# A change to a kernel

A Trainium2 kernel in raw Bass. Each change is traced through the code before it is run; then its result is given, and at the end why.

## The inputs

From the reference program:

~~~python
kernel_name = 'mk_seq_preln_d2_jaxref_r8_32ae03'
~~~

The reference program's inputs, by name, type and shape:

~~~text
L0_attn_x: float32 [8, 256, 256]
L0_attn_W: float32 [256, 256]
L0_attn_g1: float32 [16]
L0_attn_g2: float32 [16]
L0_attn_g3: float32 [16]
L0_ffn_gate_w: float32 [4, 256]
L0_ffn_w1: float32 [4, 512, 256]
L0_ffn_w3: float32 [4, 512, 256]
L0_ffn_w2: float32 [4, 256, 512]
L0_ffn_sw1: float32 [256, 256]
L0_ffn_sw3: float32 [256, 256]
L0_ffn_sw2: float32 [256, 256]
L1_attn_Wk: float32 [256, 256]
L1_attn_Wv: float32 [256, 256]
L1_attn_Wr: float32 [256, 256]
L1_attn_Wo: float32 [256, 256]
L1_attn_tm_k: float32 [1, 1, 256]
L1_attn_tm_v: float32 [1, 1, 256]
L1_attn_tm_r: float32 [1, 1, 256]
L1_attn_time_decay: float32 [256]
L1_attn_time_first: float32 [256]
L1_attn_ln_g: float32 [256]
L1_attn_ln_b: float32 [256]
L1_ffn_gate_w: float32 [8, 256]
L1_ffn_gate_b: float32 [8]
L1_ffn_w1: float32 [8, 512, 256]
L1_ffn_b1: float32 [8, 512]
L1_ffn_w2: float32 [8, 256, 256]
L1_ffn_b2: float32 [8, 256]
~~~

## The kernel

This version passes the check below. Parts that the changes do not touch are left out, as marked.

~~~python
from contextlib import ExitStack, contextmanager
import numpy as np
import concourse.bass as bass
from concourse import mybir
ALU = mybir.AluOpType
ACT = mybir.ActivationFunctionType
F32 = mybir.dt.float32
F32R = mybir.dt.float32r
AX_X = mybir.AxisListType.X
P = 128
B, T, D = 8, 256, 256
TOK = B * T
NT = TOK // P
KB = D // P
S = T // P
NH, DH = 16, 16
# ... lines 17 to 21 left out
def at_least(eng, semaphore, value):
    if not (isinstance(value, int) and value <= 0):
        eng.wait_ge(semaphore, value)
# ... lines 25 to 29 left out
        last = pe.matmul(out, lhs(a, k), rhs(c, k), start=(n == 0), stop=(n == len(steps) - 1))
# ... lines 31 to 33 left out
def shared_memory(nc, ctx):
    m = Names()
    sb = lambda name, shape, dt=F32: ctx.enter_context(nc.sbuf_tensor(name, shape, dt))
    m.x_res = sb("x_res", [P, NT, D])
    m.ident = sb("ident", [P, P])
    m.bn6 = sb("bn6", [P, NT, 6])
    m.mv = sb("mv", [P, NT, 2])
    m.var_eps = sb("var_eps", [P, NT])
    m.rstd = sb("rstd", [P, NT])
# ... lines 43 to 51 left out
    m.banks = ctx.enter_context(nc.psum_tensor("banks", [P, 8, 512], F32))
    return m
def attention_phase(nc, m, A, ctx, k, first_inputs):
    SMALL_BOUND = 60.0
    NQ, QH = 4, 4
# ... lines 57 to 59 left out
    sb = lambda name, shape, dt=F32: ctx.enter_context(nc.sbuf_tensor(f"a_{name}", shape, dt))
    sem = lambda name: nc.alloc_semaphore(f"a_{name}")
# ... lines 62 to 72 left out
    xn = sb("xn", [P, S, D])
    xt, wt_x, sq = sb("xt", [P, KB, T]), sb("wt_x", [P, 2, KB, T]), sb("sq", [P, KB, T])
# ... lines 75 to 84 left out
    (x_rest, wt_here, g_here, w_here, id_zero, id_ready, half_ready, upper_ready, iota_done,
     prep, gq_ready, col_ready, xn_ready, xt_in, xt_ready, wt_in, wt_ready, ms_in, ms_ready, rr_found, rr_ready, rr_in,
     u_ready, v_in, v_ready, q_first, q_ready, s_ready, max_found, max_ready, exp_done, turned_in, turned_ready, sum_done, rs_done,
     vr_ready, av_done, outt_ready, yraw_in, ytmp_done, ytok_done, yt_in, yt_ready, proj_in, x1_done, bn_done, aggr_done,
     eps_done, rstd_done, row_done, mean_done, w_ready) = (
        sem(n) for n in
        "x_rest wt_here g_here w_here id_zero id_ready half_ready upper_ready iota_done "
        "prep gq_ready col_ready xn_ready xt_in xt_ready wt_in wt_ready ms_in ms_ready rr_found rr_ready rr_in "
        "u_ready v_in v_ready q_first q_ready s_ready max_found max_ready exp_done turned_in turned_ready sum_done rs_done "
        "vr_ready av_done outt_ready yraw_in ytmp_done ytok_done yt_in yt_ready proj_in x1_done bn_done aggr_done "
# ... lines 95 to 100 stand in the diff
    scores = m.banks[:, 4:8, :].rearrange("p i (s t) -> p i s t", s=S)
    halves = lambda b: range(KB) if b == 0 else (None,)
    whole = lambda b: b + 2 if b >= 0 else 0
    reached = lambda b, k: whole(b) if k is None else k + 1
    by_head = lambda tile, z: tile[:, z].rearrange("p (s k i e) r d -> p k e s i r d", s=S, k=KB, i=QH)
    def schedule(w):
# ... lines 107 to 138 left out
        for b in range(B):
            for p in range(NQ):
# ... lines 141 to 176 left out
                if p == 3:
                    if b > 0:
                        w.copy_y(b - 1)
                        w.project(b - 1)
                    if b + 3 < B:
                        w.turn_x(b + 3)
# ... lines 183 to 193 stand in the diff
        w.stats(B - 1)
    def either(eng, work):
        eng.wait_ge(gq_ready, 1)
# ... lines 197 to 201 left out
    class Work:
# ... lines 203 to 225 left out
        def take_out(self, n): pass
        def rows(self, n): pass
        def collect(self, n): pass
        def turn_y(self, b): pass
        def copy_y(self, b): pass
# ... lines 231 to 236 stand in the diff
        x_tiles = A["L0_attn_x"].rearrange("(t p) d -> p t d", p=P)
        sp.dma_start(m.x_res[:, 0:S, :], x_tiles[:, 0:S, :]).then_inc(x_first[0], 16)
        for g, name in ((g1, "L0_attn_g1"), (g2, "L0_attn_g2")):
            sp.dma_start(g[:], A[name].rearrange("(o d) -> o d", o=1).broadcast_to([P, DH])).then_inc(g_here, 16)
        sp.dma_start(wt[:], A["L0_attn_WT"].rearrange("(k p) n -> p k n", p=P)).then_inc(wt_here, 16)
        sp.dma_start(m.x_res[:, S:2 * S, :], x_tiles[:, S:2 * S, :]).then_inc(x_first[1], 16)
        sp.dma_start(g_cols[:], A["L0_attn_g_cols"]).then_inc(w_here, 16)
        sp.dma_start(m.x_res[:, 2 * S:NT, :], x_tiles[:, 2 * S:NT, :]).then_inc(x_rest, 16)
        sp.dma_start(w_stage[:], A["L0_attn_W"].rearrange("(k p) n -> p k n", p=P)).then_inc(w_here, 16)
        sp.wait_ge(x_rest, 16)
        sp.wait_ge(w_here, 32)
        w13_lo, w2_lo = k.weights[1]
        rows_first = lambda name: first_inputs[name].rearrange("(k p) n -> p k n", p=P)
        e_first = lambda name, j: first_inputs[name].rearrange("e (k p) n -> p e k n", p=P)[:, :, j, :]
        for t, name in ((k.gate, "gateT"), (k.s13, "s13T"), (k.s2, "s2T")):
            sp.dma_start(t[:], rows_first(name)).then_inc(first_here, 16)
        for kb in range(KB):
# ... lines 254 to 260 stand in the diff
            def turn_x(self, b):
                pe.wait_ge(xn_ready, b + 1)
                at_least(pe, ms_ready, b)
                for k in range(KB):
                    for s in range(S):
                        last = pe.transpose(early[:, (k * S + s) * P:(k * S + s + 1) * P],
                                            xn[:, s, k * P:(k + 1) * P], m.ident[:])
                last.then_inc(xt_in, 1)
            def heads(self, b, c):
                pe.wait_ge(xt_ready, b + 1)
# ... lines 271 to 275 left out
            def mean_sq(self, b):
                pe.wait_ge(wt_ready, b + 1)
                for s in range(S):
                    for k in range(KB):
                        at = s * NH + k * NH // KB
# ... lines 281 to 283 left out
            def spread(self, b, half):
# ... lines 285 to 287 left out
                for k in range(KB) if half is None else (half,):
                    for s in range(S):
                        at = s * NH + k * NH // KB
# ... lines 291 to 300 left out
            def score(self, n):
# ... lines 302 to 309 left out
                for s in range(S):
                    for i in range(QH):
                        rows = slice(32 * i, 32 * i + 32)
# ... lines 313 to 315 left out
            def turn_e(self, n):
                if self.maxima:
                    pe.wait_ge(exp_done, 2 * n + 2)
# ... lines 319 to 340 left out
            def rows(self, n):
                pe.wait_ge(outt_ready, n + 1)
                for s in range(S):
                    last = pe.transpose(yraw(n)[:, s * P:(s + 1) * P], outt[:, n % 2, s * P:(s + 1) * P], m.ident[:])
                last.then_inc(yraw_in, 1)
            def turn_y(self, b):
                pe.wait_ge(ytok_done, NQ * b + NQ)
                pe.wait_ge(v_ready, min(b + 3, B))
                for k in range(KB):
                    for s in range(S):
                        last = pe.transpose(own[:, (k * S + s) * P:(k * S + s + 1) * P],
                                            ytok[:, b % 2, s, k * P:(k + 1) * P], m.ident[:])
                last.then_inc(yt_in, 1)
            def project(self, b):
                pe.wait_ge(yt_ready, b + 1)
                if b == 0:
                    pe.wait_ge(w_ready, 1)
                for s in range(S):
                    for k in range(KB):
# ... lines 360 to 365 stand in the diff
        either(pe, PE)
    @block.scalar
    def _(act):
        class Act(Work):
            def copy_x(self, b):
                act.wait_ge(xt_in, b + 1)
                at_least(act, wt_in, b)
                act.activation(xt[:].rearrange("p k t -> p (k t)"), early, ACT.Copy).then_inc(xt_ready, 1)
            def copy_w(self, b):
# ... lines 375 to 378 left out
                act.activation(wt_x[:, b % 2].rearrange("p k t -> p (k t)"), early, ACT.Copy).then_inc(wt_ready, 1)
# ... lines 380 to 389 left out
            def exps(self, n):
# ... lines 391 to 399 left out
                if self.maxima:
# ... lines 401 to 403 left out
                    last.then_inc(exp_done, 1)
                else:
                    act.activation(ebuf[:, n % 3, 0:SUMS_ON_DVE, :],
                                   scores[:, 0:SUMS_ON_DVE // S].rearrange("p i s t -> p (i s) t"),
                                   ACT.Exp).then_inc(exp_done, 1)
                for j in range(SUMS_ON_DVE, NB):
                    last = exp(j, True)
                last.then_inc(exp_done, 1)
            def turn_e(self, n):
                if self.maxima:
                    act.wait_ge(turned_in, n + 1)
                    at_least(act, av_done, n)
                    act.activation(turned[:], scores.rearrange("p i s t -> p (i s) t"), ACT.Copy).then_inc(turned_ready, 1)
            def take_out(self, n):
                act.wait_ge(av_done, n + 1)
                at_least(act, yraw_in, n - 1)
                act.activation(outt[:, n % 2, :], av(n), ACT.Copy).then_inc(outt_ready, 1)
            def copy_y(self, b):
# ... lines 422 to 427 stand in the diff
    def _(dve):
        class Dve(Work):
            def __init__(self, maxima):
# ... lines 431 to 438 left out
            def aggregate(self, b):
# ... lines 440 to 449 left out
                dve.tensor_scalar(m.var_eps[:, two], m.mv[:, two, 1], LN_EPS, None, ALU.add).then_inc(eps_done, 1)
# ... lines 451 to 453 left out
            def columns(self):
# ... lines 455 to 462 left out
                dve.tensor_tensor(gq_of[:, 0:1], gq_col[:], gq_of[:, 1:2], ALU.subtract).then_inc(col_ready, 1)
# ... lines 464 to 473 left out
            def root(self, b):
                dve.wait_ge(ms_in, b + 1)
                at_least(dve, rr_found, whole(b - 1))
                dve.tensor_scalar(ms_eps[:], early[:, 0:S * NH], RMS_EPS, None, ALU.add).then_inc(ms_ready, 1)
# ... lines 478 to 520 left out
            def collect(self, n):
                b, p = n // NQ, n % NQ
                k, e = p // 2, p % 2
                dve.wait_ge(yraw_in, n + 1)
                at_least(dve, ytok_done, n)
                raw = yraw(n).rearrange("p (s i r d) -> p s i r d", s=S, i=QH, r=2)
                r = rs[:, b % 2, NB * p:NB * p + NB].rearrange("p (i s) -> p s i", s=S)
                dve.tensor_tensor(ytmp[:], raw[:, :, :, 0, :], r.unsqueeze(3).broadcast_to([P, S, QH, DH]),
                                  ALU.mult).then_inc(ytmp_done, 1)
                dve.wait_ge(ytmp_done, n + 1)
                if p == 0:
                    at_least(dve, yt_in, b - 1)
                out = ytok[:, b % 2].rearrange("p s (k i e d) -> p k e s i d", k=KB, i=QH, e=2)[:, k, e]
                dve.tensor_tensor(out, raw[:, :, :, 1, :], ytmp[:], ALU.add).then_inc(ytok_done, 1)
            def add(self, b, half):
                if half is None:
                    dve.wait_ge(proj_in, S * b + S)
                    two = m.x_res[:, S * b:S * b + S, :]
                    dve.tensor_tensor(two, two, own.rearrange("p (s c) -> p s c", s=S), ALU.add).then_inc(x1_done, 1)
                else:
                    dve.wait_ge(proj_in, S * b + S)
                    one = m.x_res[:, S * b + half, :]
                    dve.tensor_tensor(one, one, own[:, half * D:(half + 1) * D], ALU.add).then_inc(x1_done, 1)
# ... lines 544 to 564 left out
    def _(pool):
        class Pool(Work):
            def deviations(self, two):
                pool.tensor_tensor(m.rstd[:, two], m.var_eps[:, two], m.neg_half[:, two], ALU.pow).then_inc(rstd_done, 1)
            def norm(self, b):
# ... lines 570 to 572 left out
                pool.wait_ge(rstd_done, min(b + 1, 4))
# ... lines 574 to 578 left out
                last.then_inc(xn_ready, 1)
# ... lines 580 to 585 left out
            def root(self, b):
                pool.wait_ge(ms_ready, b + 1)
                for half in halves(b):
# ... lines 589 to 595 left out
                    else:
                        for s in range(S):
                            at = slice(s * NH + half * NH // KB, s * NH + (half + 1) * NH // KB)
                            wide = pool.tensor_copy(rr_wide[:, at, :], rr[:, at].unsqueeze(2).broadcast_to([P, NH // KB, DH]))
                        wide.then_inc(rr_ready, 1)
            def make_q(self, b, half):
                if b == 0:
                    return
                pool.wait_ge(u_ready, whole(b))
                at_least(pool, s_ready, NQ * (b - 1))
                for e in range(2):
# ... lines 607 to 612 stand in the diff
        pool.affine_select(out=m.ident[:], in_=m.ident[:], compare_op=ALU.not_equal, fill=1.0, base=0,
                           pattern=[[-1, P]], channel_multiplier=1).then_inc(id_ready, 1)
        pool.memset(m.ones[:], 1.0).then_inc(upper_ready, 1)
        pool.wait_ge(upper_ready, 1)
# ... lines 617 to 627 left out
        pool.affine_select(out=sixteenth[:], in_=sixteenth[:], compare_op=ALU.is_ge, fill=0.0, base=0,
                           pattern=[[-DH, 8]], channel_multiplier=1).then_inc(mean_done, 1)
        pool.wait_ge(mean_done, 1)
        pool.affine_select(out=mean_of[:], in_=sixteenth[:], compare_op=ALU.is_ge, fill=0.0, base=DH - 1,
# ... lines 632 to 637 stand in the diff
        self.gated = gated
        self.slope = slope
        self.lin_bias = lin_bias
        self.tiles = 2 * NT + experts - 1
        self.hb = hidden // P
# ... lines 643 to 648 stand in the diff
    k.slot_of = sb("slot_of", [P, v.tiles], mybir.dt.uint32)
    k.expert_of = sb("expert_of", [P, v.tiles], mybir.dt.int32)
    if v.lin_bias:
        k.b1, k.b2 = sb("b1", [P, v.experts, 2 * v.hidden]), sb("b2", [P, v.experts, D], F32R)
        k.gate, k.gate_b = sb("gate", [P, KB, v.experts]), sb("gate_b", [P, v.experts])
    k.xn_dram = nc.dram_tensor(f"{v.tag}_xn", [TOK + 1, D], F32).ap()
    k.y_dram = nc.dram_tensor(f"{v.tag}_y", [2 * TOK + v.tiles * P, D], F32).ap()
    return k
def weight_part(nc, v, part, ctx, side):
    sb = lambda name, shape: ctx.enter_context(nc.sbuf_tensor(f"{v.tag}_{name}", shape, F32R, side=side))
    return ([sb(f"w13_{part}{kb}", [P, v.experts, 2 * v.hidden]) for kb in range(KB)],
            [sb(f"w2_{part}{hb}", [P, v.experts, D]) for hb in range(v.hb)])
def weight_units(v, k):
    AT_ONCE = 1024
    parts = []
    for his, los in zip(*k.weights):
        for hi, lo in zip(his, los):
            step = AT_ONCE // hi.shape[2]
# ... lines 667 to 669 left out
    def take_low(dve, n):
        hi, lo = parts[n]
        dve.wait_ge(k.hi_done, n + 1)
        dve.tensor_tensor(lo, f32(lo), f32(hi), ALU.subtract).then_inc(k.lo_done, 1)
    k.take_low = take_low
    return parts, take_low
class Ranking:
    def __init__(self, nc, m, v, k, ctx):
        E, NTL = v.experts, v.tiles
        I32, F16 = mybir.dt.int32, mybir.dt.float16
        sb = lambda name, shape, dt=F32: ctx.enter_context(nc.sbuf_tensor(f"{v.tag}k_{name}", shape, dt))
        sem = lambda name: nc.alloc_semaphore(f"{v.tag}k_{name}")
# ... lines 682 to 685 left out
        self.count_of, self.before, self.upto_here, self.full, self.rank, self.picked = (
            sb(n, [P, E, NT]) for n in ("count", "before", "upto_here", "full", "rank", "picked"))
# ... lines 688 to 697 left out
        (self.step, self.exponentials_done, self.picks, self.ranked, self.rows_ready, self.counted, self.named, self.planed,
         self.zeros_ready, self.tiles_known, self.first_plane, self.numbered) = (
            sem(n) for n in "step exponentials_done picks ranked rows_ready counted named planed "
# ... lines 701 to 705 left out
    def lay_out(self, act):
        act.activation(self.token[:], self.m.token[:], ACT.Copy).then_inc(self.numbered, 1)
        act.activation(self.numbers[:], self.m.count_up[:].unsqueeze(2).broadcast_to([P, P, 2 * NT]),
                       ACT.Copy).then_inc(self.numbered, 1)
# ... lines 710 to 713 left out
    def negate(self, act):
        act.wait_ge(self.tiles_known, 1)
        act.activation(self.tile_plane[:], self.tile_oh[:, :, 0:NT], ACT.Copy, scale=-1.0).then_inc(self.first_plane, 1)
# ... lines 717 to 734 left out
class RankSteps:
    def __init__(self, rank, dve):
        self.k, self.m, self.v, self.t, self.dve, self.done = rank.k, rank.m, rank.v, rank, dve, 0
        E = rank.v.experts
# ... lines 739 to 757 left out
    def pair(self):
# ... lines 759 to 761 left out
        dve.tensor_tensor(t.eq[:], self.k.logits[:], self.over_e(t.mx[:, 0, :]), ALU.subtract).then_inc(t.picks, 1)
# ... lines 763 to 797 left out
    def experts(self):
        t, dve, then, E, NTL = self.t, self.dve, self.then, self.v.experts, self.v.tiles
# ... lines 800 to 806 left out
    def rows(self):
        t, dve, then, k = self.t, self.dve, self.then, self.k
        dve.wait_ge(t.named, 1)
        then(dve.tensor_scalar(k.token_of[:], t.named_psum, float(TOK), None, ALU.add))
        then(dve.scalar_tensor_tensor(out=t.unused[:], in0=t.named_psum, scalar=0.0, in1=t.neg_spare[:],
                                      op0=ALU.is_equal, op1=ALU.mult))
        dve.wait_ge(t.planed, 1)
        then(dve.scalar_tensor_tensor(out=t.unused[:], in0=t.plane_psum, scalar=float(TOK), in1=t.unused[:],
                                      op0=ALU.mult, op1=ALU.subtract))
        then(dve.scalar_tensor_tensor(out=k.slot_of[:], in0=t.unused[:], scalar=2.0 * TOK, in1=t.named_psum,
                                      op0=ALU.add, op1=ALU.add))
        k.rows_known = (t.step, self.done)
# ... lines 819 to 827 left out
def first_front(nc, m, v, k, ctx, block):
    E, HS = v.experts, k.shared_hidden
    HSB = HS // P
# ... lines 831 to 843 stand in the diff
    glu = lambda c: m.banks[:, 3 + 2 * (c % 2), :]
    lin = lambda c: m.banks[:, 4 + 2 * (c % 2), :]
    result = m.banks[:, 7, :]
    @block.sync
# ... lines 848 to 855 stand in the diff
    def _(pool):
        pool.memset(spare[:], 0.0).then_inc(spare_zero, 1)
        rank.clear(pool)
# ... lines 859 to 880 stand in the diff
                    col = j * HS + hb * P
                    for kb in range(KB):
                        last = pe.matmul(bank[:, hb * S * P:(hb + 1) * S * P], k.s13[:, kb, col:col + P], xt[:, c, kb, :],
                                         start=(kb == 0), stop=(kb == KB - 1))
            last.then_inc(up_done, 1)
        def down(c):
            pe.wait_ge(h_done, c + 1)
            at_least(pe, added, c)
            for s in range(S):
                for hb in range(HSB):
# ... lines 891 to 921 stand in the diff
        def tanh(c):
            act.wait_ge(up_done, c + 1)
# ... lines 924 to 953 stand in the diff
        for c in range(5, B):
            tanh(c)
    @block.vector
    def _(dve):
        def norm(b):
            for t in range(S * b, S * b + S):
                last = dve.tensor_scalar(xn[:, t, :], m.x_res[:, t, :], m.mv[:, t, 0:1], m.rstd[:, t:t + 1],
                                         ALU.subtract, ALU.mult)
            last.then_inc(xn_ready, 1)
# ... lines 963 to 968 left out
            dve.scalar_tensor_tensor(out=h[:, c % 2], in0=s1[:, c % 2], scalar=0.5, in1=lin(c), op0=ALU.mult,
                                     op1=ALU.mult).then_inc(h_done, 1)
        def add(c):
# ... lines 972 to 998 stand in the diff
        steps.positions()
        gated(4)
        add(3)
# ... lines 1002 to 1004 left out
        steps.experts()
        steps.rows()
# ... lines 1007 to 1014 left out
def second_front(nc, m, v, k, ctx, block):
    E = v.experts
    sem = lambda name: nc.alloc_semaphore(f"{v.tag}r_{name}")
    logits_ready = sem("logits_ready")
    k.stored, k.hi_done, k.lo_done = None, sem("hi_done"), sem("lo_done")
    rank = Ranking(nc, m, v, k, ctx)
    parts, take_low = weight_units(v, k)
    AT_ROWS, BEFORE_LIST = 2, 2
    down_parts = parts[k.up_parts:]
    down_high, down_left, down_low, neg_zero, neg_ready = (
        sem(n) for n in "down_high down_left down_low neg_zero neg_ready".split())
# ... lines 1026 to 1028 left out
    left = lambda n: (m.banks[:, 4:6, :] if n == 1 else m.banks[:, 6:8, :]).rearrange("p b n -> p (b n)")
    @block.gpsimd
    def _(pool):
# ... lines 1032 to 1037 left out
    def _(pe):
# ... lines 1039 to 1055 left out
    def _(act):
        def take_high(n):
            hi, lo = parts[n]
            act.activation(hi, f32(lo), ACT.Copy).then_inc(k.hi_done, 1)
        def down_to_high(n):
            hi, lo = down_parts[n]
            act.activation(hi, f32(lo), ACT.Copy).then_inc(down_high, 1)
        def down_to_low(n):
            act.wait_ge(down_left, n + 1)
            act.activation(down_parts[n][1].rearrange("p e n -> p (e n)"), left(n), ACT.Copy).then_inc(down_low, 1)
# ... lines 1066 to 1083 left out
    def _(dve):
# ... lines 1085 to 1101 left out
def expert_phase(nc, m, v, k, ctx, block, A, r):
    HB, NTL, HID = v.hb, v.tiles, v.hidden
    GB, YB, SCATTER_LAG = 6, 8, 3
    sb = lambda name, shape, dt=F32: ctx.enter_context(nc.sbuf_tensor(f"{v.tag}x_{name}", shape, dt))
    sem = lambda name: nc.alloc_semaphore(f"{v.tag}x_{name}")
# ... lines 1107 to 1148 left out
    def _(pool):
# ... lines 1150 to 1173 left out
    if r:
        @block.sync
        def _(sp):
# ... lines 1177 to 1186 left out
    def _(pe):
        class PE:
# ... lines 1189 to 1197 left out
            def up(self, t):
                e = bass.ds(self.expert[t], 1)
                pe.wait_ge(xth, t + 1)
                pe.wait_ge(xtl, t + 1)
                at_least(pe, up_read, t - 1)
                if t == 0:
                    pe.wait_ge(k.hi_done, k.up_parts)
                    pe.wait_ge(k.lo_done, k.up_parts)
                xt = (xt_hi, xt_lo)
                for u in range(U):
                    out, cols = up_banks(t)[:, u * 512:(u + 1) * 512], slice(u * 512, (u + 1) * 512)
                    steps = [(kb, c, a) for kb in range(KB) for c in range(2) for a in range(2 - c)]
                    for i, (kb, c, a) in enumerate(steps):
                        last = pe.matmul(out, xt[a][:, t % 2, kb * P:(kb + 1) * P], k.weights[c][0][kb][:, e, cols],
                                         start=(i == 0), stop=(i == len(steps) - 1))
                last.then_inc(up_done, 1)
# ... lines 1214 to 1222 left out
            def down(self, t):
                e = bass.ds(self.expert.pop(t), 1)
                pe.wait_ge(hth, t + 1)
                pe.wait_ge(htl, t + 1)
                at_least(pe, y_done, t + 1 - len(y_banks))
                ht = (ht_hi, ht_lo)
                if v.lin_bias:
                    pe.matmul(y_psum(t), m.ones_r[:], k.b2[:, e, :], start=True, stop=False)
                steps = [(hb, c, a) for hb in range(HB) for c in range(2) for a in range(2 - c)]
                for i, (hb, c, a) in enumerate(steps):
                    last = pe.matmul(y_psum(t), ht[a][:, t % 2, hb * P:(hb + 1) * P], k.weights[c][1][hb][:, e, :],
                                     start=(i == 0 and not v.lin_bias), stop=(i == len(steps) - 1))
                last.then_inc(down_done, 1)
# ... lines 1236 to 1238 left out
    def _(act):
        class Act:
# ... lines 1241 to 1253 left out
            def up(self, t):
                if t == 0 or not v.lin_bias:
                    self.tanh(t)
# ... lines 1257 to 1262 left out
            def down(self, t):
                act.wait_ge(down_done, t + 1)
                at_least(act, scattered[t % YB], 16 * (t // YB))
                act.activation(yout[:, t % YB, :], y_psum(t), ACT.Copy).then_inc(y_done, 1)
                if r and t == PREPARE_FROM - 1:
                    act.wait_ge(r_loaded, 16 * 11)
                    act.activation(r.grown[:], r.decay[:], ACT.Exp).then_inc(decay_grown, 1)
        schedule(Act())
    @block.vector
    def _(dve):
        class Dve:
# ... lines 1274 to 1291 left out
            def up(self, t):
                if v.lin_bias:
                    e = bass.ds(self.expert.pop(t), 1)
                    dve.wait_ge(up_done, t + 1)
                    at_least(dve, h_done, t - 1)
                    dve.tensor_tensor(hb1[:, t % 2, :], up_banks(t), k.b1[:, e, :].rearrange("p e n -> p (e n)"),
                                      ALU.add).then_inc(hb1_done, 1)
                    if t == 0:
                        self.gated(t)
                else:
                    self.gated(t)
# ... lines 1303 to 1309 left out
            def down(self, t):
                if r:
                    self.prepare(t - PREPARE_FROM)
            def prepare(self, n):
# ... lines 1314 to 1320 left out
                elif 1 <= n <= 3 * KB:
                    kind, kb = (n - 1) // KB, (n - 1) % KB
# ... lines 1323 to 1333 left out
def planes_phase(nc, m, v, k, out, ctx, block):
    sb = lambda name, shape, dt=F32: ctx.enter_context(nc.sbuf_tensor(f"{v.tag}c_{name}", shape, dt))
    sem = lambda name: nc.alloc_semaphore(f"{v.tag}c_{name}")
# ... lines 1337 to 1339 left out
    rows = lambda dram, b: dram[S * P * b:S * P * (b + 1)].rearrange("(s p) d -> p s d", p=P)
# ... lines 1341 to 1344 left out
    def _(act):
# ... lines 1346 to 1349 left out
    def _(dve):
# ... lines 1351 to 1361 left out
    def _(sp):
# ... lines 1363 to 1372 left out
    sb = lambda name, shape, dt=F32: ctx.enter_context(nc.sbuf_tensor("r_" + name, shape, dt))
# ... lines 1374 to 1376 left out
    r.decay, r.first, r.gain, r.shift = (sb(n, [P, EB]) for n in ("decay", "first", "gain", "shift"))
# ... lines 1378 to 1380 left out
def rwkv_phase(nc, m, r, k, ctx, block, A, v, later):
    EB = KB
    NEVER = -1e38
    YB = 4
    sb = lambda name, shape, dt=F32: ctx.enter_context(nc.sbuf_tensor("r_" + name, shape, dt))
    sem = lambda name: nc.alloc_semaphore("r_" + name)
# ... lines 1387 to 1389 left out
    spare = sb("spare", [1, D])
    ve_in, less_mean, neg_mean = sb("ve_in", [P, NT]), sb("less_mean", [P, NT]), sb("neg_mean", [P, NT])
    xn = sb("xn", [P, S, D])
    xt = sb("xt", [P, 2, KB, T + 1])
# ... lines 1394 to 1398 left out
        sb(n, [P, EB, T]) for n in ("e2v", "e1a", "num", "den", "rden", "wkv", "sq", "rw"))
    ve, rstd = sb("ve", [P, S]), sb("rstd", [P, S])
# ... lines 1401 to 1409 left out
        sem(n) for n in "later_here bias_here bias_zero bias_high bias_low".split())
# ... lines 1411 to 1483 left out
        for step in (w.centre, w.square, w.gate, w.shift, w.add_shift, w.project, w.deviate, w.vary):
# ... lines 1485 to 1496 left out
    class Work:
# ... lines 1498 to 1502 left out
        def turn(self, b): pass
        def take_x(self, b): pass
# ... lines 1505 to 1514 left out
        def gate(self, b): pass
        def shift(self, b): pass
        def add_shift(self, b): pass
        def project(self, b): pass
        def deviate(self, b): pass
        def vary(self, b): pass
        def add(self, b): pass
# ... lines 1522 to 1526 left out
    def _(sp):
# ... lines 1528 to 1533 left out
        for b in range(B):
# ... lines 1535 to 1547 left out
            elif b > YB + 1:
                kb = b - YB - 2
# ... lines 1550 to 1559 left out
    def _(pe):
        class PE(Work):
            def turn(self, b):
                pe.wait_ge(done["xn_ready"], b + 1)
                at_least(pe, done["xt_ready"], b)
                for kb in range(KB):
                    for s in range(S):
                        last = pe.transpose(bank(0)[:, (kb * S + s) * P:(kb * S + s + 1) * P],
                                            xn[:, s, kb * P:(kb + 1) * P], m.ident[:])
                last.then_inc(done["xt_in_psum"], 1)
# ... lines 1570 to 1597 left out
            def project(self, b):
                pe.wait_ge(done["rw_done"], b + 1)
                at_least(pe, done["x_done"], b)
                for s in range(S):
                    for eb in range(EB):
                        last = pe.matmul(bank(6)[:, s * D:(s + 1) * D], rw[:, eb, s * P:(s + 1) * P],
                                         r.wo_gain[:, eb, :], start=(eb == 0), stop=(eb == EB - 1))
                last.then_inc(done["out_done"], 1)
# ... lines 1606 to 1624 left out
            def late_gates(self, c):
# ... lines 1626 to 1629 left out
                for s in range(S):
                    at = (S * c + s) * v.experts
# ... lines 1632 to 1638 left out
    def _(act):
        class Act(Work):
# ... lines 1641 to 1654 left out
            def take_x(self, b):
                act.wait_ge(done["xt_in_psum"], b + 1)
                at_least(act, done["v_done"], b - 1)
                act.activation(xt[:, b % 2, :, 1:T + 1], bank(0).rearrange("p (k t) -> p k t", k=KB),
                               ACT.Copy).then_inc(done["xt_ready"], 1)
# ... lines 1660 to 1710 left out
    def _(dve):
        class Dve(Work):
# ... lines 1713 to 1777 left out
            def gate(self, b):
# ... lines 1779 to 1791 left out
            def add(self, b):
                dve.wait_ge(done["out_done"], b + 1)
                dve.wait_ge(done["rstd_done"], b + 1)
                dve.wait_ge(done["shift_added"], b + 1)
                for s in range(S):
                    x_t = m.x_res[:, S * b + s, :]
                    last = dve.scalar_tensor_tensor(out=x_t, in0=bank(6)[:, s * D:(s + 1) * D], scalar=rstd[:, s:s + 1],
                                                    in1=x_t, op0=ALU.mult, op1=ALU.add)
                last.then_inc(done["x_done"], 1)
                dve.wait_ge(done["x_done"], b + 1)
                for t in range(S * b, S * b + S):
                    last = dve.bn_stats(m.bn6[:, t, :], m.x_res[:, t, :])
                last.then_inc(done["bn_done"], 1)
            def level(self, b):
# ... lines 1806 to 1812 left out
                dve.tensor_scalar(m.var_eps[:, two], m.mv[:, two, 1], LN_EPS, None, ALU.add).then_inc(done["eps_done"], 1)
        schedule(Dve())
    @block.gpsimd
    def _(pool):
        class Pool(Work):
# ... lines 1818 to 1824 left out
            def root(self, b):
                two = slice(S * b, S * b + S)
                pool.wait_ge(done["ve_in_done"], b + 1)
                pool.tensor_tensor(m.rstd[:, two], ve_in[:, two], m.neg_half[:, 0:S], ALU.pow).then_inc(done["root_done"], 1)
                pool.wait_ge(done["root_done"], b + 1)
                pool.tensor_tensor(neg_mean[:, two], less_mean[:, two], m.rstd[:, two], ALU.mult).then_inc(done["neg_mean_ready"], 1)
# ... lines 1831 to 1835 left out
            def vary(self, b):
                pool.wait_ge(done["ve_done"], b + 1)
                at_least(pool, done["x_done"], b)
                pool.tensor_tensor(rstd[:], ve[:], m.neg_half[:, 0:S], ALU.pow).then_inc(done["rstd_done"], 1)
# ... lines 1840 to 1847 left out
            def level(self, b):
                two = slice(S * b, S * b + S)
                pool.wait_ge(done["eps_done"], b + 1)
                pool.tensor_tensor(m.rstd[:, two], m.var_eps[:, two], m.neg_half[:, 0:S], ALU.pow).then_inc(done["next_rstd"], 1)
                pool.wait_ge(done["next_rstd"], b + 1)
                pool.tensor_tensor(neg_mean[:, two], less_mean[:, two], m.rstd[:, two], ALU.mult).then_inc(done["next_mean"], 1)
        pool.memset(f32(later.b2[:]), 0.0).then_inc(bias_zero, 1)
        pool.memset(spare[:], 0.0).then_inc(done["spare_zero"], 1)
# ... lines 1856 to 1859 left out
def build_program(nc, A, out):
    with ExitStack() as ctx:
        m = shared_memory(nc, ctx)
        layer = lambda tag: {name[3:]: ap for name, ap in A.items() if name.startswith(tag)}
        first = Mixture("f0", 4, 512, "all", True, 1.0, 0)
# ... lines 1865 to 1874 stand in the diff
    before = nc.snapshot_sems()
    with ExitStack() as scope:
# ... lines 1877 to 1894 stand in the diff
        weights.close()
        later = mixture_memory(nc, later_v, kept, "right")
        later.weights = [None, weight_part(nc, later_v, "lo", kept, "right")]
        rwkv_phase(nc, m, r, k, scope, block, later_inputs, later_v, later)
    return later
def second_layer(nc, m, v, k, out):
    with phase(nc) as scope:
        k.weights[0] = weight_part(nc, v, "hi", scope, "left")
# ... lines 1903 to 1931 left out
def kernel(**inputs):
# ... lines 1933 to 1936 left out
    A = {name[3:]: nc.dram_tensor(name, a.shape, mybir.dt.from_np(a.dtype), kind="ExternalInput").ap()
# ... lines 1938 to 1942 left out
~~~

## The check

Each version is built for the chip and then run in the instruction-level simulator with its race detector on. The run must end, and the outputs must be finite and agree with the reference within bounds. A version can fail by a data race, a semaphore race, a deadlock, NaN or inf, wrong values, a read of memory that it has not written, or a refusal by the build. The simulator fills memory that was never written with NaN and refuses most reads of bytes that still belong to an earlier tile.

## Change 1, to the kernel above

~~~diff
--- before.py
+++ after.py
@@ -95,6 +95,8 @@
         "eps_done rstd_done row_done mean_done w_ready".split())
     x_first = [sem(f"x{b}_here") for b in range(2)]
     first_here = sem("first_here")
+    early_normed, early_in, early_turned, early_stored = (
+        sem(n) for n in "early_normed early_in early_turned early_stored".split())
     own, early = m.banks[:, 0, :], m.banks[:, 1, :]
     av = lambda n: m.banks[:, 2 + n % 2, 0:T]
     yraw = lambda n: m.banks[:, 2 + n % 2, T:2 * T]
@@ -183,11 +185,21 @@
                     if b > 0:
                         w.add(b - 1, None)
                 w.av(n)
+                if b == B - 2:
+                    w.early_norm(p)
         last = NQ * B - 1
-        for step in (w.take_out, w.rows, w.collect):
-            step(last)
-        for step in (w.turn_y, w.copy_y, w.project):
-            step(B - 1)
+        w.take_out(last)
+        w.early_turn(0)
+        w.rows(last)
+        w.early_turn(1)
+        w.collect(last)
+        w.turn_y(B - 1)
+        w.copy_y(B - 1)
+        w.early_turn(2)
+        w.project(B - 1)
+        w.early_turn(3)
+        for c in range(EARLY):
+            w.early_gates(c)
         w.stats(B - 2)
         for s in range(S):
             w.add(B - 1, s)
@@ -231,6 +243,9 @@
         def project(self, b): pass
         def add(self, b, s): pass
         def stats(self, b): pass
+        def early_norm(self, c): pass
+        def early_turn(self, c): pass
+        def early_gates(self, c): pass
     block = ctx.enter_context(nc.Block())
     @block.sync
     def _(sp):
@@ -254,7 +269,12 @@
             sp.dma_start(f32(w13_lo[kb][:]), e_first("w13T", kb)).then_inc(first_here, 16)
         for hb, part in enumerate(w2_lo):
             sp.dma_start(f32(part[:]), e_first("w2T", hb)).then_inc(first_here, 16)
+        for c in range(EARLY):
+            sp.wait_ge(early_normed, c + 1)
+            sp.dma_start(k.xn_dram[S * P * c:S * P * (c + 1)].rearrange("(s p) d -> p s d", p=P),
+                         k.xn[:, S * c:S * c + S, :]).then_inc(early_stored, 16)
         sp.wait_ge(first_here, 16 * (3 + KB + len(w2_lo)))
+        sp.wait_ge(early_stored, 16 * EARLY)
     @block.tensor
     def _(pe):
         class PE(Work):
@@ -360,6 +380,21 @@
                         last = pe.matmul(own[:, s * D:(s + 1) * D], yt[:, k, s * P:(s + 1) * P], w_g3[:, k, :],
                                          start=(k == 0), stop=(k == KB - 1))
                     last.then_inc(proj_in, 1)
+            def early_turn(self, c):
+                if c == 0:
+                    pe.wait_ge(exp_done, 2 * NQ * B)
+                pe.wait_ge(early_normed, c + 1)
+                for kb in range(KB):
+                    for s in range(S):
+                        last = pe.transpose(m.banks[:, 4 + c, (kb * S + s) * P:(kb * S + s + 1) * P],
+                                            k.xn[:, S * c + s, kb * P:(kb + 1) * P], m.ident[:])
+                last.then_inc(early_in, 1)
+            def early_gates(self, c):
+                if c == 0:
+                    pe.wait_ge(first_here, 16 * (3 + KB + len(k.weights[1][1])))
+                    pe.wait_ge(ms_ready, B)
+                pe.wait_ge(early_turned, c + 1)
+                gate_products(pe, m, k, c)
         pe.wait_ge(id_ready, 1)
         pe.wait_ge(mean_done, 2)
         pe.wait_ge(wt_here, 16)
@@ -422,6 +457,9 @@
                 act.wait_ge(yt_in, b + 1)
                 at_least(act, proj_in, b)
                 act.activation(yt[:].rearrange("p k t -> p (k t)"), own, ACT.Copy).then_inc(yt_ready, 1)
+            def early_turn(self, c):
+                act.wait_ge(early_in, c + 1)
+                act.activation(k.xt[:, c].rearrange("p k t -> p (k t)"), m.banks[:, 4 + c, :], ACT.Copy).then_inc(early_turned, 1)
         act.preload_act_table(ACT.Exp)
         either(act, Act)
     @block.vector
@@ -607,6 +645,11 @@
                     last = pool.tensor_scalar(qt[:, b % 2, e].rearrange("p k t -> p (k t)"),
                                               ut[:, b % 2].rearrange("p k t -> p (k t)"), gq_of[:, e:e + 1], None, ALU.mult)
                 last.then_inc(q_ready, 1)
+            def early_norm(self, c):
+                for t in range(S * c, S * c + S):
+                    last = pool.tensor_scalar(k.xn[:, t, :], m.x_res[:, t, :], m.mv[:, t, 0:1], m.rstd[:, t:t + 1],
+                                              ALU.subtract, ALU.mult)
+                last.then_inc(early_normed, 1)
         pool.memset(m.ident[:], 0.0).then_inc(id_zero, 1)
         pool.memset(m.neg_half[:], -0.5).then_inc(half_ready, 1)
         pool.wait_ge(id_zero, 1)
@@ -632,6 +675,14 @@
                            pattern=[[DH, 8]], channel_multiplier=-1).then_inc(mean_done, 1)
         pool.wait_ge(half_ready, 1)
         schedule(Pool(False))
+EARLY = 4
+def gate_products(pe, m, k, b):
+    for s in range(S):
+        at = (S * b + s) * k.experts
+        for kb in range(KB):
+            last = pe.matmul(m.banks[:, 1, at:at + k.experts], k.xt[:, b, kb, s * P:(s + 1) * P], k.gate[:, kb, :],
+                             start=(kb == 0), stop=(kb == KB - 1))
+    return last
 class Mixture:
     def __init__(self, tag, experts, hidden, gated, shared, slope, lin_bias):
         self.tag, self.experts, self.hidden, self.shared = tag, experts, hidden, shared
@@ -643,6 +694,7 @@
 def mixture_memory(nc, v, ctx, side):
     k = Names()
     sb = lambda name, shape, dt=F32: ctx.enter_context(nc.sbuf_tensor(f"{v.tag}_{name}", shape, dt, side=side))
+    k.experts = v.experts
     k.logits = sb("logits", [P, v.experts, NT])
     k.weight = sb("weight", [P, 2, NT])
     k.token_of = sb("token_of", [P, v.tiles], mybir.dt.uint32)
@@ -831,13 +883,12 @@
     sb = lambda name, shape, dt=F32: ctx.enter_context(nc.sbuf_tensor(f"{v.tag}r_{name}", shape, dt))
     sem = lambda name: nc.alloc_semaphore(f"{v.tag}r_{name}")
     th, s1, h = (sb(n, [P, 2, HSB * S * P]) for n in ("th", "s1", "h"))
-    xt = sb("xt", [P, B, KB, S * P])
-    xn, spare = sb("xn", [P, NT, D]), sb("spare", [1, D])
+    xn, xt, spare = k.xn, k.xt, sb("spare", [1, D])
     (xn_ready, xt_in, xt_ready, logits_in, logits_ready, spare_zero, up_done, th_done, s1_done, h_done, down_done, added) = (
         sem(n) for n in "xn_ready xt_in xt_ready logits_in logits_ready spare_zero up_done th_done s1_done h_done "
         "down_done added".split())
     k.stored, k.hi_done, k.lo_done = (sem(n) for n in "stored hi_done lo_done".split())
-    k.all_stored = 16 * (B + 1)
+    k.all_stored = 16 * (B - EARLY + 1)
     rank = Ranking(nc, m, v, k, ctx)
     parts, take_low = weight_units(v, k)
     k.all_known = ((k.hi_done, k.all_parts), (k.lo_done, k.all_parts))
@@ -848,8 +899,8 @@
     def _(sp):
         sp.wait_ge(spare_zero, 1)
         sp.dma_start(k.xn_dram[TOK:TOK + 1], spare[:]).then_inc(k.stored, 16)
-        for b in range(B):
-            sp.wait_ge(xn_ready, b + 1)
+        for b in range(EARLY, B):
+            sp.wait_ge(xn_ready, b - EARLY + 1)
             sp.dma_start(k.xn_dram[S * P * b:S * P * (b + 1)].rearrange("(s p) d -> p s d", p=P),
                          xn[:, S * b:S * b + S, :]).then_inc(k.stored, 16)
     @block.gpsimd
@@ -859,22 +910,18 @@
     @block.tensor
     def _(pe):
         def turn(b):
-            pe.wait_ge(xn_ready, b + 1)
-            at_least(pe, xt_ready, b - 1)
+            pe.wait_ge(xn_ready, b - EARLY + 1)
+            at_least(pe, xt_ready, b - EARLY - 1)
             for kb in range(KB):
                 for s in range(S):
-                    last = pe.transpose(m.banks[:, b % 2, (kb * S + s) * P:(kb * S + s + 1) * P],
+                    last = pe.transpose(m.banks[:, 2 * (b % 2), (kb * S + s) * P:(kb * S + s + 1) * P],
                                         xn[:, S * b + s, kb * P:(kb + 1) * P], m.ident[:])
             last.then_inc(xt_in, 1)
         def gates(b):
-            pe.wait_ge(xt_ready, b + 1)
-            for s in range(S):
-                at = (S * b + s) * E
-                for kb in range(KB):
-                    last = pe.matmul(m.banks[:, 2, at:at + E], xt[:, b, kb, s * P:(s + 1) * P], k.gate[:, kb, :],
-                                     start=(kb == 0), stop=(kb == KB - 1))
-            last.then_inc(logits_in, 1)
+            pe.wait_ge(xt_ready, b - EARLY + 1)
+            gate_products(pe, m, k, b).then_inc(logits_in, 1)
         def up(c):
+            at_least(pe, xt_ready, c - EARLY + 1)
             at_least(pe, h_done, c - 1)
             for j, bank in enumerate((glu(c), lin(c))):
                 for hb in range(HSB):
@@ -891,31 +938,32 @@
                     last = pe.matmul(result[:, s * D:(s + 1) * D], h[:, c % 2, hb * S * P + s * P:hb * S * P + (s + 1) * P],
                                      k.s2[:, hb, :], start=(hb == 0), stop=(hb == HSB - 1))
             last.then_inc(down_done, 1)
-        turn(0)
-        turn(1)
-        gates(0)
         up(0)
-        for c in range(3):
-            for b in (2 * c + 2, 2 * c + 3):
-                turn(b)
-                gates(b - 1)
+        turn(4)
+        turn(5)
+        gates(4)
+        up(1)
+        down(0)
+        gates(5)
+        turn(6)
+        gates(6)
+        turn(7)
+        up(2)
+        gates(7)
+        down(1)
+        for c in range(2, B - 1):
             up(c + 1)
             if c == 2:
-                gates(B - 1)
-            down(c)
-        for c in range(3, B - 1):
-            up(c + 1)
-            if c == 3:
                 rank.count(pe)
-            elif c == 5:
+            elif c == 4:
                 rank.list(pe)
             down(c)
         down(B - 1)
     @block.scalar
     def _(act):
         def take_x(b):
-            act.wait_ge(xt_in, b + 1)
-            act.activation(xt[:, b].rearrange("p k t -> p (k t)"), m.banks[:, b % 2, :], ACT.Copy).then_inc(xt_ready, 1)
+            act.wait_ge(xt_in, b - EARLY + 1)
+            act.activation(xt[:, b].rearrange("p k t -> p (k t)"), m.banks[:, 2 * (b % 2), :], ACT.Copy).then_inc(xt_ready, 1)
         def take_high(n):
             hi, lo = parts[n]
             act.activation(hi, f32(lo), ACT.Copy).then_inc(k.hi_done, 1)
@@ -924,30 +972,26 @@
             at_least(act, s1_done, c - 1)
             act.activation(th[:, c % 2], glu(c), ACT.Tanh, scale=v.slope / 2).then_inc(th_done, 1)
         act.preload_act_table(ACT.Exp)
-        take_x(0)
-        take_high(0)
-        take_x(1)
-        take_high(1)
+        for n in range(3):
+            take_high(n)
         tanh(0)
-        for n in (2, 3):
-            take_x(n)
-            take_high(n)
+        take_x(4)
+        take_x(5)
+        take_high(3)
         take_high(4)
         tanh(1)
         take_high(5)
-        take_x(4)
         take_high(6)
-        take_x(5)
+        take_x(6)
         take_high(7)
+        take_x(7)
         take_high(8)
+        take_high(9)
         tanh(2)
-        take_high(9)
-        take_x(6)
-        take_high(10)
-        take_x(7)
         rank.lay_out(act)
         tanh(3)
         rank.exponentials(act)
+        take_high(10)
         take_high(11)
         tanh(4)
         rank.negate(act)
@@ -972,27 +1016,26 @@
             two = m.x_res[:, S * c:S * c + S, :]
             dve.wait_ge(down_done, c + 1)
             dve.tensor_tensor(two, two, result.rearrange("p (s c) -> p s c", s=S), ALU.add).then_inc(added, 1)
-        for b in range(B):
+        for b in range(EARLY, B):
             norm(b)
         take_low(dve, 0)
+        take_low(dve, 1)
         gated(0)
-        for n in range(1, 5):
+        for n in range(2, 5):
             take_low(dve, n)
         gated(1)
         add(0)
-        for n in range(5, 8):
+        for n in range(5, 10):
             take_low(dve, n)
         gated(2)
-        add(1)
-        for n in range(8, 10):
-            take_low(dve, n)
-        dve.wait_ge(logits_in, B)
-        dve.tensor_copy(k.logits[:], m.banks[:, 2, 0:NT * E].rearrange("p (t e) -> p e t", e=E)).then_inc(logits_ready, 1)
+        dve.wait_ge(logits_in, B - EARLY)
+        dve.tensor_copy(k.logits[:], m.banks[:, 1, 0:NT * E].rearrange("p (t e) -> p e t", e=E)).then_inc(logits_ready, 1)
         dve.wait_ge(logits_ready, 1)
         steps = rank.Steps(dve)
         steps.choose(0)
         steps.choose(1)
         steps.pair()
+        add(1)
         gated(3)
         add(2)
         steps.place()
@@ -1865,10 +1908,11 @@
         second = Mixture("f1", 8, 256, "two", False, 1.702, 1)
         with ExitStack() as kept, ExitStack() as weights:
             k = mixture_memory(nc, first, ctx, "left")
-            first_weights(nc, first, k, weights)
+            early = weights.enter_context(ExitStack())
+            first_weights(nc, first, k, weights, early)
             with phase(nc) as scope:
                 attention_phase(nc, m, A, scope, k, layer("f0_"))
-            later = first_layer(nc, m, first, k, weights, A, layer("f1_"), second, kept)
+            later = first_layer(nc, m, first, k, weights, early, A, layer("f1_"), second, kept)
             second_layer(nc, m, second, later, out)
 @contextmanager
 def phase(nc):
@@ -1877,18 +1921,21 @@
         yield scope
     nc.clear_and_free_semaphores(nc.allocated_since(before))
     nc.all_engine_barrier()
-def first_weights(nc, v, k, ctx):
+def first_weights(nc, v, k, ctx, early):
     sb = lambda name, shape: ctx.enter_context(nc.sbuf_tensor(f"{v.tag}_{name}", shape, F32, side="right"))
     k.shared_hidden = 256
     k.gate, k.s13 = sb("gate", [P, KB, v.experts]), sb("s13", [P, KB, 2 * k.shared_hidden])
     k.s2 = sb("s2", [P, k.shared_hidden // P, D])
     k.weights = [None, weight_part(nc, v, "lo", ctx, "right")]
-def first_layer(nc, m, v, k, weights, all_inputs, later_inputs, later_v, kept):
+    left = lambda name, shape: early.enter_context(nc.sbuf_tensor(f"{v.tag}_{name}", shape, F32))
+    k.xn, k.xt = left("rows_normed", [P, NT, D]), left("rows_turned", [P, B, KB, S * P])
+def first_layer(nc, m, v, k, weights, early, all_inputs, later_inputs, later_v, kept):
     with phase(nc) as scope:
         k.weights[0] = weight_part(nc, v, "hi", weights, "right")
         block = scope.enter_context(nc.Block())
         with ExitStack() as front:
             first_front(nc, m, v, k, front, block)
+        early.close()
         r = rwkv_memory(nc, scope)
         with ExitStack() as buffers:
             expert_phase(nc, m, v, k, buffers, block, all_inputs, r)
~~~

### Trace

1. The hunks in order.
- New semaphores `early_normed, early_in, early_turned, early_stored` in the attention phase.
- The loop gains `w.early_norm(p)` at `b == B - 2`. The tail interleaves `early_turn(0..3)` and then runs `early_gates(0..3)`.
- Sync stores four blocks of `k.xn` to `k.xn_dram` and waits for 64.
- PE transposes into banks 4 to 7, then puts gate products in bank 1. Act copies banks 4 to 7 into `k.xt`. Pool writes `k.xn`.
- The front's norms, turns, gates and row stores handle only blocks 4 to 7: turns go to banks 0 and 2, logits to bank 1, `all_stored` becomes 80, and the PE, Act and DVE orders change.
- `k.xn` and `k.xt` move to a left-side stack `early`, opened before attention and closed after the front.

2. Names and memory lifetime. `first_weights` runs before `attention_phase` and sets `k.xn`, `k.xt`, `k.gate` and `k.weights[1]`; `mixture_memory` sets `k.experts` and `k.xn_dram`. `EARLY` and `gate_products` are module level. On the left side the order is m, k, xn/xt, then attention's tensors, which are freed first. The front's tensors then go on top and are freed before `early.close()`, so the frees are last in, first out. The later `weights.close()` meets an empty stack. The 32 KiB is new only to attention; the front loses as much as it gains. Attention's total cannot be formed from the printed lines.

3. Does `early_norm` read final values? At b=6, p=0..3, Pool reads `m.x_res`, `m.mv` and `m.rstd` for tiles 2c and 2c+1. By the end of b=5, `w.add(b - 1, None)` has covered blocks 0 to 4. `stats(B - 2)` and `stats(B - 1)` stay in the tail, so the loop's own stats stop at block 5; the natural spacing puts block 3's at b=5. The calling line is left out. `deviations` on Pool is the writer of `rstd`, and it needs `var_eps` from DVE, whose chain runs x1, bn, aggr, eps. If Pool waited on eps for block 3, then x_res and mv are ordered as well.

4. Is `rstd` itself ordered, Pool write to Pool read, with no wait in `early_norm`? The Trainium skill's GPSIMD page says consecutive Pool instructions do not synchronise different cores. Here each core reads only its own 16 partitions, all `[:, t]`, so the cross-core hazard does not arise. Between stats and the read, Pool also does `pool.wait_ge(u_ready, whole(b))` in `make_q`, which follows DVE work fed by Pool's own `rr_ready`. The exact interleaving is left out; the suspicion weakens but is not fully closed.

5. Banks 4 to 7. The scores' last readers are the exps of n=31. Each n increments `exp_done` twice on either path, so the total is 64, and PE waits `exp_done, 2 * NQ * B` = 64. On the maxima path Act also copies `scores` in `turn_e(31)`. PE's `av(31)` precedes `early_turn(0)`, and its operand there is `turned`; its wait is left out. Each c has its own bank, so Act reading bank 4 cannot meet PE writing bank 5. Act waits `early_in, c + 1`, and the increment sits on the last transpose.

6. Tail order as a cycle question. PE runs early_turn(0), rows(31), early_turn(1), turn_y(7), early_turn(2), project(7), early_turn(3), gates. Act runs take_out(31), early_turn(0), (1), copy_y(7), (2), (3). PE's first turn needs only exps and Pool. `rows` needs `outt_ready` 32, which comes before Act's early turns. `copy_y(7)` needs `yt_in` 8, which PE issues before early_turn(2). `project` needs `yt_ready` 8, issued before Act's early_turn(2). No cycle.

7. Bank 1 in attention. `early` is written by turn_x, the heads and mean_sq; the printed reuse test in `turn_x` is `at_least(pe, ms_ready, b)`, so DVE's `root` frees it. PE waits `ms_ready, B` = 8, after block 7's root. `first_here` is awaited at 16*(3+2+4)=144, the full sum of all nine DMAs, so no partial count can meet it. The `gate` load is among them.

8. Logits. E=4, so block b writes columns 8b to 8b+7: early ones 0 to 31, front ones 32 to 63. By the PSUM page, a start flag clears bits over the bank but not data, and each two-step group finishes before the next starts, so the earlier sums stay. The front's banks are 0 and 2 (turns), 3 and 5 (glu), 4 and 6 (lin), 7 (result); bank 1 is written only by gates in the printed lines. DVE waits `logits_in, B - EARLY` = 4 from PE, whose matmuls complete in order, so the early products are covered too. Rank's banks are left out, but its count depends on picks made after the logits are copied.

9. Front turns. turn(4): `xn_ready` 1, bank 0. turn(5): `xn_ready` 2, bank 2. turn(6): `xt_ready` at least 1, so take_x(4) has freed bank 0. turn(7): at least 2, bank 2. gates(7): `xt_ready` 4. up(4) asks 1 and up(7) asks 4. up(0..3) use `k.xt` from the previous phase, behind its barrier. These all match.

10. Front cycle check. Act: high 0-2, tanh(0), x4, x5, high 3-4, tanh(1), high 5-6, x6, high 7, x7, high 8-9, tanh(2). DVE: low 0-1 needs 2 highs; gated(0) needs tanh(0); low 2-4 needs 5, done before tanh(1) and awaiting of DVE only the norms, which come ahead of low 0; gated(1); add(0) needs down(0), which PE issues after up(1); low 5-9 needs 10, issued before tanh(2). PE's down(0) needs h_done 1, satisfied. gates(7) comes before down(1), so DVE's logits wait does not need the moved add(1). down(2) needs added 2, and add(1) now follows `pair`. All proceed.

11. `rank.count` moves to after up(3), before down(2), while DVE does add(2) before `place`. If count waited for something in `place`, add(2) would wait for down(2) behind it. Count's wait is left out; the one-hot choices come from `choose`, ahead of add(2). gated(3) needs up(3), which is before count. `list` likewise moves before down(4); its waits are unseen.

12. Stores. Front: spare plus blocks 4 to 7 makes 5*16=80, equal to `16 * (B - EARLY + 1)`. Blocks 0 to 3 are awaited with 64 in attention. Sync uses `xn_ready, b - EARLY + 1`, which is 1 to 4.

13. The moved left layout puts rwkv's and the experts' buffers over xn and xt, and up(7) reads xt late. The waits before their first writes are left out, so no printed line shows a fault.

14. Weighing: the printed counts, banks and orders all agree. The riskiest new access is PE's transposes into banks 4 to 7, closed, but for the maxima path's copy of `scores`, by `pe.wait_ge(exp_done, 2 * NQ * B)`. Remaining doubt lies in the buffer overlay, the moved rank steps and the Pool `rstd` read. The forecast is a pass.

Verdict before the run: it passes the check (chance of passing: 70 in 100).

### Result

The version failed with a data race.

~~~text
RaceCondition: Single-core race (core 0)
READ(rstd) without proper synchronization with prior op WRITE(rstd) which is Pool instruction #76, but this READ is only synchronized with Pool instructions through #75.
Prior Instruction I-5714 :  PL TensorTensor wait:S[a_eps_done]>=12 out=[dt.float32@rstd_set+6:[[16, 128], [1, 2]]] in=[dt.float32@var_eps_set+6:[[16, 128], [1, 2]], dt.float32@neg_half_set+6:[[512, 128], [1, 2]]] op=AluOpType.pow  update:S[a_rstd_done]++1
Current Instruction I-5727 :  PL TensorScalarPtr out=[dt.float32@f0_rows_normed_set+1536:[[4096, 128], [1, 256]]] in=[dt.float32@x_res_set+1536:[[4096, 128], [1, 256]], dt.float32@mv_set+12:[[32, 128], [1, 1]], dt.float32@rstd_set+6:[[16, 128], [1, 1]]] op0=AluOpType.subtract reverse0=False op1=AluOpType.mult reverse1=False apply_transpose=False is_tensor_scalar_addr=False is_scalar_tensor_tensor=False is_tensor_tensor_scan=False negate_second_output=False 
~~~

## Trying a fix

The prior instruction in the message writes `rstd` from element 6, two elements long: `deviations` for tiles 6 and 7, gated on `a_eps_done` 12. The current one is `early_norm(3)`, reading `m.rstd[:, 6:7]` beside `x_res` offset 6 * 256 = 1536. The write is Pool instruction #76, and the read is ordered only through #75. `deviations` signals its end on `rstd_done`, but the added `early_norm` waits for nothing; step 4 took Pool's own order and the earlier `u_ready` wait as nearly enough. The repair tried here supplies a wait on `rstd_done` covering every root issued so far. Its calling lines are left out, so the count is kept in `deviations` itself. The wait serves all four blocks, so tiles 0 to 5 no longer rest on incidental waits.

~~~diff
--- before.py
+++ after.py
@@ -603,5 +603,7 @@
     def _(pool):
         class Pool(Work):
+            deviated = 0
             def deviations(self, two):
+                self.deviated += 1
                 pool.tensor_tensor(m.rstd[:, two], m.var_eps[:, two], m.neg_half[:, two], ALU.pow).then_inc(rstd_done, 1)
             def norm(self, b):
@@ -647,4 +649,5 @@
                 last.then_inc(q_ready, 1)
             def early_norm(self, c):
+                pool.wait_ge(rstd_done, self.deviated)
                 for t in range(S * c, S * c + S):
                     last = pool.tensor_scalar(k.xn[:, t, :], m.x_res[:, t, :], m.mv[:, t, 0:1], m.rstd[:, t:t + 1],
~~~

Each `deviations` call adds one to both the Python count and `rstd_done`, so the wait asks only for increments already issued earlier on Pool: it covers the reported write and cannot close a cycle. The write's own wait on `a_eps_done` likely orders the statistics and `x_res` too. The count would fall short only if a left-out line also raises `rstd_done`. Larger doubt lies in faults hidden behind the first: the moved rank steps and the buffers laid over `xn` and `xt`. Chance of passing: 73 in 100.

The patched version passed the check.

The run confirms that a wait on `rstd_done` for the roots issued so far is enough for the check; the patched version was not run on a chip. It removes the reported race, since the wait rests on the writer's own completion. The read of block c needs only that block's root, so covering every root issued so far was a choice and not something the repair must do. The wait may also take in a later block's root, depending on calling lines left out. No part of the change is lost.

## Why change 1 failed

Pool issue order does not count as completion for this check: a Pool reader needs a wait that reaches the completion of the write, directly or through a chain of waits, or an explicit drain of Pool between the two. That issue order does not count comes from the message, which counts ordering only through the instruction before the write.

Before the change, the printed reader of these roots was the front's `norm` on DVE, in the next phase, behind the `nc.all_engine_barrier()` that ends attention. The change moved the read of blocks 0 to 3 onto Pool inside attention, ahead of that barrier.

On a chip the harm is unclear. Both instructions start at partition 0, so each Q7 core reads only partitions it wrote itself. The GPSIMD page's measured stale read concerns a different core, so it does not settle this case.

The trace in hindsight. Step 4 asked the right question and answered it with the wrong rule. It said "the cross-core hazard does not arise", which holds for the core map but does not supply the completion wait that the check demands. It then leaned on `pool.wait_ge(u_ready, whole(b))`. Such a chain covers only Pool work up to the `rr_ready` increment it rests on; nothing was shown to place block 3's `deviations` before that.

Step 3 used "If Pool waited on eps" only for `x_res` and `mv`, and left `rstd` to step 4. The wait on eps orders the inputs of the write, not its result.

The printed code showed the convention: `norm` has `pool.wait_ge(rstd_done, min(b + 1, 4))`, and the rwkv `root` waits `done["root_done"]` between its `pow` into `m.rstd` and its own read of it. Step 14 listed the read as doubt, yet named the transposes into banks 4 to 7 the riskiest new access and forecast a pass. The patched version passed with those transposes, the moved rank steps and the buffer overlay as they stood.

To carry over. When a change adds a Pool instruction that reads a buffer an earlier Pool instruction wrote, look for a wait on that write's own increment with a value that covers that block, for a wait or a chain of waits that rests on it or on the increment of a later Pool compute instruction, or for an explicit drain of Pool between the two. A wait on the write's inputs, or matching partitions per core, does not satisfy this check.
